# A change to a kernel

A Trainium2 kernel in raw Bass. Each change is traced through the code before it is run; then its result is given, and at the end why.

## The inputs

From the reference program:

~~~python
kernel_name = 'mk_seq_preln_d1_jaxref_r4_00af31'
~~~

The reference program's inputs, by name, type and shape:

~~~text
L0_attn_x: float32 [4, 2048, 256]
L0_attn_Wq: float32 [256, 256]
L0_attn_bq: float32 [256]
L0_attn_Wk: float32 [256, 256]
L0_attn_bk: float32 [256]
L0_attn_Wv: float32 [256, 256]
L0_attn_bv: float32 [256]
L0_attn_Wo: float32 [256, 256]
L0_attn_bo: float32 [256]
L0_ffn_W_r: float32 [256, 256]
L0_ffn_W_k: float32 [256, 256]
L0_ffn_W_v: float32 [256, 256]
L0_ffn_mu_r: float32 [256]
L0_ffn_mu_k: float32 [256]
~~~

## The kernel

This version passes the check below. Parts that the changes do not touch are left out, as marked.

~~~python
from contextlib import ExitStack
import concourse.bass as bass
from concourse import mybir
F32 = mybir.dt.float32
F16 = mybir.dt.float16
I32 = mybir.dt.int32
ALU = mybir.AluOpType
ACT = mybir.ActivationFunctionType
AX = mybir.AxisListType
P = 128
B, N, C, H = 4, 2048, 256, 16
D = C // H
KH = C // P
TB = 512
TT = TB // P
BLOCKS = B * N // TB
BPB = N // TB
G = 4
UNITS = B * H // G
QB = N // TB
ITS = UNITS * QB
CH = N // P
KB = N // TB
PARTS = 2
PAIRS = ((0, 0), (1, 0), (0, 1))
SR = len(PAIRS) * D
MR = SR + PARTS
HALF = P // 2
GP = G // 2
QRING = 4
OUTPUTS = 2 * G
STORES = 4 + 4
GAIN = 2.0 ** 8
SCALE = float(D) ** 0.5 / GAIN
SHIFT_UNIT = 2.0 ** 14
EPS = 1e-5
RSQRT_SEED = float(0x5F3759DF)
DMA = 16
class Steps:
    CREDIT = 2
    def __init__(self, sem, names):
        self.sem, self.names = sem, names
    def start(self, eng):
        eng.sem_inc(self.sem, self.CREDIT * len(self.names))
    def done(self, ins):
        ins.then_inc(self.sem, 1)
    def done_alone(self, eng):
        eng.sem_inc(self.sem, 1)
    def value(self, block, name):
        return (block + self.CREDIT) * len(self.names) + self.names.index(name) + 1
    def wait(self, eng, block, name):
        eng.wait_ge(self.sem, self.value(block, name))
LN_STEPS = ([f"stats{t}" for t in range(TT)] + ["all stats"] + [f"meanvar{t}" for t in range(TT)] +
            ["eps", "shift", "seed"] + [f"newton{n}{s}" for n in range(3) for s in "abc"] +
            [f"norm{t}" for t in range(TT)])
def settle(eng, sem):
    eng.sem_inc(sem, 1)
def layernorm(dve, steps, blk, x, xn, stats, mv, w, ready=None):
    ve, half, y, t, z = (w[:, n, :] for n in range(5))
# ... lines 60 to 78 left out
        steps.done(dve.scalar_tensor_tensor(out=z, in0=t, scalar=-0.5, in1=ve, op0=ALU.mult, op1=ALU.mult))
        steps.wait(dve, blk, f"newton{n}b")
        steps.done(dve.scalar_tensor_tensor(out=y, in0=z, scalar=1.5, in1=y, op0=ALU.add, op1=ALU.mult))
# ... lines 82 to 89 left out
    pool.affine_select(out=ident[:, :], in_=ident[:, :], compare_op=ALU.not_equal, fill=1.0, base=0,
                       pattern=[[-1, P]], channel_multiplier=1).then_inc(sem, 1)
class AttendInputs:
    K_INC, Q_INC, V_INC = DMA * len(PAIRS), DMA * len(PAIRS) * 2, DMA
    def __init__(self, ctx, nc, q_d, k_d, v_d):
        self.q_d, self.k_d, self.v_d = q_d, k_d, v_d
        self.ks = ctx.enter_context(nc.sbuf_tensor("a_ks", [P, 2, GP, N], F16))
        self.qs = ctx.enter_context(nc.sbuf_tensor("a_qs", [P, QRING, GP * TB], F16))
        self.v_in = ctx.enter_context(nc.sbuf_tensor("a_vin", [P, 2, CH, G * D], F32))
        self.s_k = ctx.enter_context(nc.semaphore("a_s_k"))
        self.s_q = ctx.enter_context(nc.semaphore("a_s_q"))
        self.s_v = ctx.enter_context(nc.semaphore("a_s_v"))
        self.s_unit = ctx.enter_context(nc.semaphore("a_s_unit"))
        self.s_wr = [ctx.enter_context(nc.semaphore(f"p_s_wr{s}")) for s in range(2)]
    def set_unit(self, pool):
        for par in range(2):
            pool.memset(self.ks[par * HALF + 32:par * HALF + 64, :, :, :], SHIFT_UNIT).then_inc(self.s_unit, 1)
            pool.wait_ge(self.s_unit, par + 1)
    def load_k(self, sp, piece):
        g = piece % G
        for r, (_, a) in enumerate(PAIRS):
            row = (g % 2) * HALF + r * D
            sp.dma_start(self.ks[row:row + D, (piece // G) % 2, g // 2, :],
                         self.k_d[piece // H, (piece // (H // KH)) % KH, a,
                                  bass.ds((piece % (H // KH)) * D, D), :]).then_inc(self.s_k, DMA)
    def load_q(self, sp, it):
        seq, grp, qb = it // (G * QB), (it // QB) % G, it % QB
        src = self.q_d[seq * QB + qb, grp // 2, :, bass.ds((grp % 2) * G * D, G * D), :].rearrange(
            "a (u e d) t -> a e d u t", e=2, d=D)
        for par in range(2):
            for r, (a, _) in enumerate(PAIRS):
                row = par * HALF + r * D
                sp.dma_start(self.qs[row:row + D, it % QRING, :].rearrange("p (u t) -> p u t", u=GP),
                             src[a, par]).then_inc(self.s_q, DMA)
    def load_v(self, sp, piece):
        c = (piece % G) * (CH // G)
        sp.dma_start(self.v_in[:, (piece // G) % 2, bass.ds(c, CH // G), :],
                     self.v_d[piece // G, :, bass.ds(c, CH // G), :]).then_inc(self.s_v, DMA)
    def first(self, sp, n):
        if n == 0:
            sp.wait_ge(self.s_unit, 2)
        else:
            sp.wait_ge(self.s_k, self.K_INC * n)
            sp.wait_ge(self.s_q, self.Q_INC * min(n, QRING - 1))
            sp.wait_ge(self.s_v, self.V_INC * n)
        self.load_k(sp, n)
        if n < QRING - 1:
            self.load_q(sp, n)
        self.load_v(sp, n)
class MixInputs:
    HH = H // KH
    N_IN = (HH + 2) * KH
    W = H * N // P
    NW = 4 + 3 + 1
    def __init__(self, ctx, nc, x, num_d, den_d, rden_d, bv, woT, bo, wrT, wkT, wvT, mu_r, mu_k):
        def sb(name, shape):
            return ctx.enter_context(nc.sbuf_tensor(name, shape, F32))
        def sem(name):
            return ctx.enter_context(nc.semaphore(name))
        def two(name, shape):
            return [sb(f"m_{name}{s}", shape) for s in range(2)]
        self.x_v = x.rearrange("b (m t p) c -> (b m) p t c", p=P, t=TT)
        self.num_d, self.den_d, self.rden_d = num_d, den_d, rden_d
        self.weights = {"o": woT, "r": wrT, "k": wkT, "v": wvT}
        self.columns = {"bv": bv, "mr": mu_r, "mk": mu_k}
        self.bo = bo
        self.w_sb = {n: sb(f"m_w{n}", [P, KH, C]) for n in "orkv"}
        self.col = {n: sb(f"m_{n}", [P, KH]) for n in ("bv", "mr", "mk")}
        self.bo_sb = sb("m_bo", [P, C])
        self.x_sb = two("x", [P, TT, C])
        self.num, self.rden, self.hT = (two(n, [P, KH, TB]) for n in ("num", "rden", "hT"))
        self.den, self.inv = sb("m_den", [P, B, self.W]), sb("m_inv", [P, B, self.W])
        self.o_sb = sb("a_o", [P, TB])
        self.s_w, self.s_gate, self.s_inv = sem("m_s_w"), sem("m_s_gate"), sem("m_s_inv")
        self.s_den, self.s_rden = ([sem(f"m_s_{n}{seq}") for seq in range(B)] for n in ("den", "rden"))
        self.s_in = [sem(f"m_s_in{s}") for s in range(2)]
        self.s_num = sem("a_s_out")
        self.ln = Steps(sem("m_s_ln"), ["x10", "x11"] + LN_STEPS)
        self.pf = Steps(sem("m_s_pf"), ["proj0", "proj"])
        self.gf = Steps(sem("m_s_gf"), ["h0", "h1", "xb"])
        self.af = Steps(sem("m_s_af"), ["bias0", "bias1"])
    def by_seq(self, t, seq):
        return t[seq].rearrange("h (a w) -> (h a) w", w=self.W)
# ... lines 173 to 213 left out
            self.gf.wait(ac, blk, f"h{k}")
            self.af.done(ac.activation(self.hT[n % 2][:, k, :], self.hT[n % 2][:, k, :], ACT.Identity,
                                       bias=self.col["bv"][:, k:k + 1]))
def stage_project(nc, psum, x, wqT, wkT, wvT, bq, bk, q_d, k_d, v_d, ahead):
    with ExitStack() as ctx:
        def sb(name, shape, dt):
            return ctx.enter_context(nc.sbuf_tensor(name, shape, dt))
        def sem(name):
            return ctx.enter_context(nc.semaphore(name))
# ... lines 223 to 225 left out
        scaled = sb("p_sb", [P, 2 * KH], F32)
# ... lines 227 to 233 left out
        xnT = [sb(f"p_xnT{s}", [P, KH, TB], F32) for s in range(2)]
        full = [sb(f"p_full{s}", [P, 4, TB], F32) for s in range(2)]
        parts = [sb(f"p_parts{s}", [P, 4, PARTS, TB], F16) for s in range(2)]
        v_sb = [sb(f"p_v{s}", [P, TT, C], F32) for s in range(2)]
        stats = sb("p_stats", [P, TT, 6], F32)
        mv = sb("p_mv", [P, TT, 2], F32)
        work = sb("p_work", [P, 5, TT], F32)
        s_w = sem("p_s_w")
        s_id = sem("p_s_id")
        s_sq, s_sum, s_gain = sem("p_s_sq"), sem("p_s_sum"), sem("p_s_gain")
        s_gate = sem("p_s_gate")
        s_x = [sem(f"p_s_x{s}") for s in range(2)]
        s_wr = ahead.s_wr
        jobs = [("q", 0), ("q", 1), ("k", 0), ("k", 1)]
        ln = Steps(sem("p_s_ln"), LN_STEPS)
        pe = Steps(sem("p_s_pe"), [f"{n}{h}" for n, h in jobs] + ["v0", "v1"])
        pt = Steps(sem("p_s_pt"), ["turned0", "turned1"])
        act = Steps(sem("p_s_act"), ["xnT0", "xnT1"])
        av = Steps(sem("p_s_av"), [f"{s}{n}{h}" for n, h in jobs for s in ("full_", "part0_")] + ["v0", "v1"])
        least = Steps(sem("p_s_least"), [f"part1_{n}{h}" for n, h in jobs])
        x_v = x.rearrange("b (m t p) c -> (b m) p t c", p=P, t=TT)
        block = ctx.enter_context(nc.Block())
        @block.sync
        def _(sp):
            def load(s, blk):
                sp.dma_start(x_sb[s][:, :, :], x_v[blk, :, :, :]).then_inc(s_x[s], DMA)
            def store(s, blk):
                av.wait(sp, blk, "v1")
                settle(sp, s_gate)
                seq, tb = blk // BPB, blk % BPB
                for n in range(4):
                    sp.dma_start(v_d[seq * 4 + n, :, bass.ds(tb * TT, TT), :],
                                 v_sb[s][:, :, n * G * D:(n + 1) * G * D]).then_inc(s_wr[s], DMA)
                for j, (n, h) in enumerate(jobs):
                    least.wait(sp, blk, f"part1_{n}{h}")
                    settle(sp, s_gate)
                    dst = (q_d[blk, h] if n == "q" else
                           k_d[seq, h, :, :, bass.ds(tb * TB, TB)])
                    sp.dma_start(dst.rearrange("a p t -> p a t"), parts[s][:, j, :, :]).then_inc(s_wr[s], DMA)
            for s in range(2):
                sp.sem_inc(s_wr[s], DMA)
                load(s, s)
            for n, src in (("q", wqT), ("k", wkT), ("v", wvT)):
                sp.dma_start(w_sb[n][:, :, :], src.rearrange("(k p) n -> p k n", p=P)).then_inc(s_w, DMA)
            for n, src in enumerate((bq, bk)):
                sp.dma_start(bias[:, n * KH:(n + 1) * KH], src).then_inc(s_w, DMA)
            with sp.Fori(0, BLOCKS // 2 - 1) as turn:
                for s in range(2):
                    blk = turn * 2 + s
                    ln.wait(sp, blk, f"norm{TT - 1}")
                    settle(sp, s_gate)
                    load(s, blk + 2)
                    store(s, blk)
            for s in range(2):
                blk = BLOCKS - 2 + s
                av.wait(sp, blk - 1, "v1")
                settle(sp, s_gate)
                ahead.first(sp, s)
                store(s, blk)
        @block.gpsimd
        def _(pool):
            least.start(pool)
            make_identity(pool, ident, s_id)
            pool.memset(ones[:, :], 1.0).then_inc(s_id, 1)
            pool.wait_ge(s_id, 3)
            ahead.set_unit(pool)
            with pool.Fori(0, BLOCKS // 2) as turn:
                for s in range(2):
                    for j, (n, h) in enumerate(jobs):
                        av.wait(pool, turn * 2 + s, f"part0_{n}{h}")
                        least.done(pool.tensor_tensor(parts[s][:, j, 1, :], full[s][:, j, :],
                                                      parts[s][:, j, 0, :], ALU.subtract))
        @block.vector
        def _(dve):
            ln.start(dve)
            def gains():
                square, r, e, u = (ratio[:, n, :] for n in range(4))
                dve.wait_ge(s_w, DMA * 5)
                dve.tensor_tensor(bound[:, :], bias[:, :], bias[:, :], ALU.mult).then_inc(s_gain, 1)
                dve.wait_ge(s_gain, 1)
                dve.wait_ge(s_sum, 1)
                dve.scalar_tensor_tensor(out=bound[:, :], in0=psum[:, 7, 0:2 * KH], scalar=float(C),
                                         in1=bound[:, :], op0=ALU.mult, op1=ALU.add).then_inc(s_gain, 1)
                dve.wait_ge(s_gain, 2)
                dve.tensor_scalar(bound[:, :], bound[:, :], 1e-30, 1e30, ALU.max, ALU.min).then_inc(s_gain, 1)
                dve.wait_ge(s_gain, 3)
                dve.reciprocal(square, bound[:, 0:KH]).then_inc(s_gain, 1)
                dve.wait_ge(s_gain, 4)
                dve.tensor_tensor(r, square, bound[:, KH:2 * KH], ALU.mult).then_inc(s_gain, 1)
                dve.wait_ge(s_gain, 5)
                dve.tensor_scalar(r, r, 1e-36, 1e36, ALU.max, ALU.min).then_inc(s_gain, 1)
                dve.wait_ge(s_gain, 6)
                dve.tensor_scalar(e.bitcast(I32), r.bitcast(I32), 23, None, ALU.logical_shift_right
                                  ).then_inc(s_gain, 1)
                dve.wait_ge(s_gain, 7)
                dve.tensor_scalar(u.bitcast(I32), e.bitcast(I32), 1.0, None, ALU.add).then_inc(s_gain, 1)
                dve.wait_ge(s_gain, 8)
                dve.tensor_scalar(e.bitcast(I32), u.bitcast(I32), 2, None, ALU.logical_shift_right
                                  ).then_inc(s_gain, 1)
                dve.wait_ge(s_gain, 9)
                dve.tensor_scalar(gain[:, 0:KH].bitcast(I32), e.bitcast(I32), 99.0, 2.0 ** 23, ALU.add, ALU.mult
                                  ).then_inc(s_gain, 1)
                dve.tensor_scalar(u.bitcast(I32), e.bitcast(I32), -1.0, 163.0, ALU.mult, ALU.add
                                  ).then_inc(s_gain, 1)
                dve.wait_ge(s_gain, 11)
                dve.tensor_scalar(gain[:, KH:2 * KH].bitcast(I32), u.bitcast(I32), 2.0 ** 23, None, ALU.mult
                                  ).then_inc(s_gain, 1)
                dve.wait_ge(s_gain, 12)
                dve.tensor_tensor(scaled[:, :], bias[:, :], gain[:, :], ALU.mult).then_inc(s_gain, 1)
            def norm(blk, s, turn):
                dve.wait_ge(s_x[s], DMA * (turn + 1))
                layernorm(dve, ln, blk, x_sb[s], xn[s], stats, mv, work)
            def pair(turn, last):
                for s in range(2):
                    blk = turn * 2 + s
                    if not (last and s):
                        norm(blk + 1, 1 - s, turn + s)
            norm(0, 0, 0)
            gains()
            with dve.Fori(0, BLOCKS // 2 - 1) as turn:
                pair(turn, False)
            pair(BLOCKS // 2 - 1, True)
# ... lines 356 to 409 left out
        def _(ac):
            act.start(ac)
            av.start(ac)
            ac.wait_ge(s_w, DMA * 5)
            for n in range(2):
                ac.activation(w_sq[:, n, :, :], w_sb["qk"[n]][:, :, :], ACT.Square).then_inc(s_sq, 1)
            def keep_turned(blk, s):
                for h in range(KH):
                    pt.wait(ac, blk, f"turned{h}")
                    act.done(ac.copy(xnT[s][:, h, :], psum[:, h, :]))
            def keep_v(blk, s, half):
                pe.wait(ac, blk, f"v{half}")
                av.done(ac.copy(v_sb[s][:, 2 * half:2 * half + 2, :].rearrange("p t c -> p (t c)"),
                                psum[:, 6 + half, :]))
            def pair(turn, last):
                for s in range(2):
                    blk = turn * 2 + s
                    ac.wait_ge(s_wr[s], DMA * (STORES * turn + 1))
                    for j, (n, h) in enumerate(jobs):
                        pe.wait(ac, blk, f"{n}{h}")
                        col = "qk".index(n) * KH + h
                        av.done(ac.activation(full[s][:, j, :], psum[:, 2 + j, :], ACT.Identity,
                                              bias=scaled[:, col:col + 1], scale=gain[:, col:col + 1]))
                        av.done(ac.activation(parts[s][:, j, 0, :], psum[:, 2 + j, :], ACT.Identity,
                                              bias=scaled[:, col:col + 1], scale=gain[:, col:col + 1]))
                    keep_v(blk, s, 0)
                    if not (last and s):
                        keep_turned(blk + 1, 1 - s)
                    keep_v(blk, s, 1)
            keep_turned(0, 0)
            ac.wait_ge(s_gain, 13)
            with ac.Fori(0, BLOCKS // 2 - 1) as turn:
                pair(turn, False)
            pair(BLOCKS // 2 - 1, True)
def stage_attend(nc, psum, num_d, den_d, inputs, ahead):
    AHEAD = 5
    LEAD = CH + AHEAD
    STEPS = ITS * CH
    ST, O, RING, NRING = 0, 4, 5, 3
    CHAIN = 4
    TURN_J, TURN_I = 2, 2
    with ExitStack() as ctx:
        def sb(name, shape, dt):
            return ctx.enter_context(nc.sbuf_tensor(name, shape, dt))
        def sem(name):
            return ctx.enter_context(nc.semaphore(name))
        ks, qs, v_in = inputs.ks, inputs.qs, inputs.v_in
        v_st = sb("a_vst", [P, CH, G, 32], F32)
        p_sb = sb("a_p", [P, 2, G, TB], F32)
        o_sb = ahead.o_sb
        ident = sb("a_ident", [P, P], F16)
        mx = sb("a_mx", [P, G * TT, KB], F32)
        m = sb("a_m", [P, G * TT], F32)
        m_parts = sb("a_mparts", [P, PARTS, G * TT], F16)
# ... lines 464 to 466 left out
        s_k, s_q, s_v = inputs.s_k, inputs.s_q, inputs.s_v
        s_vc = sem("a_s_vc")
        s_st = sem("a_s_st")
        s_exp = sem("a_s_exp")
        s_sp = sem("a_s_sp")
        s_mx = sem("a_s_mx")
        s_ch = sem("a_s_ch")
        s_mr = sem("a_s_mr")
        s_pv = sem("a_s_pv")
        s_oe = sem("a_s_oe")
        s_out = ahead.s_num
        K_INC, Q_INC, V_INC = inputs.K_INC, inputs.Q_INC, inputs.V_INC
        M_INC, OUT_INC = DMA * PARTS * 2, DMA * OUTPUTS
        def after(eng, sem, value):
            if value > 0:
                eng.wait_ge(sem, value)
        def turn_at(pit):
            return (pit + 1) * CH + TURN_J
        def slot(j, i):
            turns = (j - TURN_J + (i >= TURN_I)  - 1) // CH if j >= TURN_J else 0
            return 4 * j + i + max(turns, 0)
        def turn_slot(pit):
            return 4 * min(turn_at(pit), STEPS) + (TURN_I if pit + 1 < ITS else 0) + pit
        def bank(n):
            return RING + n % NRING
        def peak_of(j):
            pit, ps = j // CH, j % CH
            return pit, ps // 8, (ps // 2) % TT, ps % 2
        block = ctx.enter_context(nc.Block())
        @block.sync
        def _(sp):
            def rows(it):
                sp.wait_ge(s_mx, turn_slot(it) + 1)
                for a in range(PARTS):
                    for par in range(2):
                        row, src = par * HALF + SR + a, (a * 2 + par) * GP * TT
                        sp.dma_start(qs[row:row + 1, it % QRING, :].rearrange("o (n p) -> o n p", p=P),
                                     m_rows[src:src + GP * TT, :]).then_inc(s_mr, DMA)
            def out(it):
                sp.wait_ge(s_oe, it + 1)
                seq, grp, qb = it // (G * QB), (it // QB) % G, it % QB
                for g in range(G):
                    head, row = grp * G + g, 32 * g
                    sp.dma_start(num_d[bass.ds(head * D, D), bass.ds(seq * N + qb * TB, TB)],
                                 o_sb[row:row + D, :]).then_inc(s_out, DMA)
                    sp.dma_start(den_d[seq, bass.ds(head, 1), bass.ds(qb * TB, TB)],
                                 o_sb[row + D:row + D + 1, :]).then_inc(s_out, DMA)
            def body(it):
                sp.wait_ge(s_st, it * 2 * CH + 1)
                sp.wait_ge(s_vc, (it // QB) * CH + CH)
                if it + G < ITS:
                    inputs.load_k(sp, it + G)
                    inputs.load_v(sp, it + G)
                if it + QRING - 1 < ITS:
                    inputs.load_q(sp, it + QRING - 1)
                if it + 1 < ITS:
                    rows(it + 1)
                sp.wait_ge(s_k, K_INC * min(it + G + 1, ITS))
                sp.wait_ge(s_v, V_INC * min(it + G + 1, ITS))
                sp.wait_ge(s_q, Q_INC * min(it + QRING, ITS))
                out(it)
            sp.sem_inc(s_out, DMA)
            for n in range(2, G):
                inputs.first(sp, n)
            for s in range(2):
                sp.wait_ge(inputs.s_wr[s], DMA * (STORES * (BLOCKS // 2) + 1))
            rows(0)
            for it in range(ITS):
                if it == ITS - 2:
                    ahead.load_constants(sp)
                    for seq in range(B - 1):
                        ahead.load_sums(sp, seq)
                if it == ITS - 1:
                    for seq in range(B - 1):
                        ahead.store_inverse(sp, seq)
                    for n in range(2):
                        sp.wait_ge(ahead.s_rden[0], DMA)
                        ahead.load(sp, n, n)
                body(it)
        @block.gpsimd
        def _(pool):
            ahead.gf.start(pool)
            make_identity(pool, ident, s_id)
            pool.memset(v_st[:, :, :, :], 0.0).then_inc(s_one, 1)
            pool.wait_ge(s_one, 1)
            pool.memset(v_st[:, :, :, D:D + 1], 1.0).then_inc(s_one, 1)
            pool.wait_ge(s_one, 2)
            for u in range(UNITS):
                for c in range(CH):
                    if c % (CH // G) == 0:
                        pool.wait_ge(s_v, V_INC * (u * G + c // (CH // G) + 1))
                    after(pool, s_pv, (u * QB - 1) * CH + c + 1)
                    pool.tensor_copy(v_st[:, c, :, 0:D],
                                     v_in[:, u % 2, c, :].rearrange("p (g d) -> p g d", g=G)).then_inc(s_vc, 1)
            pool.wait_ge(ahead.s_w, DMA * ahead.NW)
            for n in range(2):
                ahead.heads(pool, n, n)
        @block.scalar
        def _(ac):
            ahead.af.start(ac)
            def exp(it, c):
                after(ac, s_pv, it * CH + c - 1)
                for half in range(2):
                    ac.wait_ge(s_st, it * 2 * CH + 2 * c + half + 1)
                    ac.activation(p_sb[:, c % 2, 2 * half:2 * half + 2, :],
                                  psum[:, ST + 2 * half:ST + 2 * half + 2, :], ACT.Exp,
                                  scale=SCALE).then_inc(s_exp, 1)
            def keep_output(it):
                ac.wait_ge(s_pv, it * CH + CH)
                ac.wait_ge(s_out, it * OUT_INC + DMA)
                ac.copy(o_sb[:, :], psum[:, O, :]).then_inc(s_oe, 1)
            for it in range(ITS):
                for c in range(CH):
                    exp(it, c)
                    if c == 0 and it:
                        keep_output(it - 1)
            ac.wait_ge(ahead.s_w, DMA * ahead.NW)
            ahead.add_bias(ac, 0, 0)
            keep_output(ITS - 1)
        @block.vector
        def _(dve):
            def chain(pit, k):
                if k == 0:
                    dve.wait_ge(s_mx, slot(pit * CH + CH - 1, 3) + 1)
                    ins = dve.tensor_reduce(m[:, :], mx[:, :, :], AX.X, ALU.max)
                elif k == 1:
                    dve.wait_ge(s_ch, pit * CHAIN + 1)
                    ins = dve.tensor_scalar(m[:, :], m[:, :], -1.0 / SHIFT_UNIT, None, ALU.mult)
                elif k == 2:
                    dve.wait_ge(s_ch, pit * CHAIN + 2)
                    ins = dve.tensor_copy(m_parts[:, 0, :], m[:, :])
                else:
                    dve.wait_ge(s_ch, pit * CHAIN + 3)
                    ins = dve.tensor_tensor(m_parts[:, 1, :], m[:, :], m_parts[:, 0, :], ALU.subtract)
                ins.then_inc(s_ch, 1)
            def keep_rows(pit):
                n = turn_slot(pit)
                dve.wait_ge(s_sp, n + 1)
                after(dve, s_mr, M_INC * pit)
                dve.tensor_copy(m_rows[:, :], psum[0:PARTS * G * TT, bank(n), 0:P // 2].bitcast(F16)
                                ).then_inc(s_mx, 1)
            ahead.ln.start(dve)
            for j in range(STEPS):
                pit, pair, t, half = peak_of(j)
                for i in range(4):
                    if pit and (j % CH, i) == (TURN_J, TURN_I):
                        keep_rows(pit - 1)
                    n = slot(j, i)
                    if pit and (j % CH, i) == (0, 0):
                        dve.wait_ge(s_ch, (pit - 1) * CHAIN + 1)
                    dve.wait_ge(s_sp, n + 1)
                    par, kb = i % 2, 2 * half + i // 2
                    dve.tensor_reduce(mx[:, (par * GP + pair) * TT + t, kb:kb + 1], psum[:, bank(n), :],
                                      AX.X, ALU.max).then_inc(s_mx, 1)
                    if pit and j % CH == 0 and i < CHAIN - 1:
                        chain(pit - 1, i + 1)
                if j % CH == CH - 1:
                    chain(pit, 0)
            for k in range(1, CHAIN):
                chain(ITS - 1, k)
            keep_rows(ITS - 1)
            for seq in range(B - 1):
                ahead.invert(dve, seq)
        @block.tensor
        def _(te):
            def scores(it, c, pair):
                after(te, s_exp, (it * CH + c - 1) * 2 + pair + 1)
                for par in range(2):
                    row = par * HALF
                    mm = te.matmul(psum[:, ST + 2 * pair + par, :],
                                   ks[row:row + MR, (it // QB) % 2, pair, c * P:(c + 1) * P],
                                   qs[row:row + MR, it % QRING, pair * TB:(pair + 1) * TB], start=True, stop=True)
                mm.then_inc(s_st, 1)
            def peaks(j, i):
                pit, pair, t, half = peak_of(j)
                kb, at = 2 * half + i // 2, pair * TB + t * P
                if pit and (j % CH, i) == (TURN_J, TURN_I):
                    turn(pit - 1)
                after(te, s_mx, slot(j, i + 1) + 1 - NRING)
                for par in range(2):
                    row = par * HALF
                    te.matmul(psum[:, bank(slot(j, i + par)), :], qs[row:row + SR, pit % QRING, at:at + P],
                              ks[row:row + SR, (pit // QB) % 2, pair, kb * TB:(kb + 1) * TB],
                              start=True, stop=True).then_inc(s_sp, 1)
            def turn(pit):
                n = turn_slot(pit)
                te.wait_ge(s_ch, CHAIN * (pit + 1))
                te.wait_ge(s_mx, n + 1 - NRING)
                te.transpose(psum[0:PARTS * G * TT, bank(n), 0:P // 2].bitcast(F16),
                             m_parts[:, :, :].rearrange("p a n -> p (a n)"), ident[:, :]).then_inc(s_sp, 1)
            def loaded(j):
                pit, ps = j // CH, j % CH
                if ps == 0:
                    te.wait_ge(s_q, Q_INC * (pit + 1))
                if pit % QB == 0 and ps in (0, 8):
                    te.wait_ge(s_k, K_INC * (pit + (2 if ps == 0 else 4)))
            def times_v(it, c):
                te.wait_ge(s_exp, (it * CH + c) * 2 + 2)
                te.wait_ge(s_vc, (it // QB) * CH + c + 1)
                if c == 0:
                    after(te, s_oe, it)
                for g in range(G):
                    mm = te.matmul(psum[32 * g:32 * g + 32, O, :], v_st[:, c, g, :],
                                   p_sb[:, c % 2, g, :], start=(c == 0), stop=(c == CH - 1))
                mm.then_inc(s_pv, 1)
            ahead.pf.start(te)
            te.wait_ge(s_id, 2)
# ... lines 674 to 677 left out
            for n in range(STEPS):
                it, c, j = n // CH, n % CH, n + LEAD
                if c == 0:
                    te.wait_ge(s_mr, M_INC * (it + 1))
                scores(it, c, 0)
                if j < STEPS:
                    loaded(j)
                    peaks(j, 0)
                scores(it, c, 1)
                if n:
                    times_v((n - 1) // CH, (n - 1) % CH)
                if j < STEPS:
                    peaks(j, 2)
                if j == turn_at(ITS - 1):
                    turn(ITS - 1)
            times_v(ITS - 1, CH - 1)
def stage_mix(nc, psum, inputs, out):
    with ExitStack() as ctx:
        def sb(name, shape, dt):
            return ctx.enter_context(nc.sbuf_tensor(name, shape, dt))
        def sem(name):
            return ctx.enter_context(nc.semaphore(name))
# ... lines 700 to 714 left out
        s_id, s_gate = sem("m_s_id"), inputs.s_gate
# ... lines 716 to 720 left out
        at = Steps(sem("m_s_at"), ["xT0", "xT1"])
# ... lines 722 to 734 left out
        def uses(blk):
            return blk // 2
        @block.sync
        def _(sp):
            def back(blk, n):
                gb.wait(sp, blk, "y")
                settle(sp, s_gate)
                sp.dma_start(out_v[blk, :, :, :], y[n % 2][:, :, :]).then_inc(s_out[n % 2], DMA)
            for s in range(2):
                sp.sem_inc(s_out[s], DMA)
            def turn(blk, n):
                if there(blk + 3):
                    inputs.load(sp, blk + 3, n + 3)
                back(blk, n)
            sp.wait_ge(inputs.s_num, DMA * (OUTPUTS * ITS + 1))
            inputs.load_sums(sp, B - 1)
            for seq in range(1, B - 1):
                sp.wait_ge(inputs.s_rden[seq], DMA)
            inputs.load(sp, 2, 2)
            inputs.store_inverse(sp, B - 1)
            sp.wait_ge(inputs.s_rden[B - 1], DMA)
            turns(sp, turn)
            for s in range(2):
                sp.wait_ge(s_out[s], DMA * (BLOCKS // 2 + 1))
        @block.gpsimd
        def _(pool):
            gb.start(pool)
            make_identity(pool, ident, s_id)
            def turn(blk, n):
                s = n % 2
                ab.wait(pool, blk, "relu")
                pb_.wait(pool, blk - 1, "v")
                gb.done(pool.tensor_tensor(ka[:, :, :], kr[:, :, :], kr[:, :, :], ALU.mult))
                if there(blk + 2):
                    inputs.heads(pool, blk + 2, n + 2)
                vy.wait(pool, blk, "gated")
                gb.done(pool.tensor_tensor(y[s][:, :, :], y[s][:, :, :], x1[n % BPB][:, :, :], ALU.add))
            turns(pool, turn)
        @block.scalar
        def _(ac):
            for steps in (at, ab):
                steps.start(ac)
            def keep_turned(blk, n):
                for k in range(KH):
                    pf_t.wait(ac, blk, f"turned{k}")
                    vb.wait(ac, blk - 1, "prev")
                    at.done(ac.copy(xT[n % 2][:, k, 1:TB + 1], psum[:, 2 + k, :]))
            def turn(blk, n):
                s = n % 2
                pb_.wait(ac, blk, "k")
                gb.wait(ac, blk - 1, "sq")
                ab.done(ac.activation(kr[:, :, :], psum[:, 4:6, :], ACT.Relu))
                pb_.wait(ac, blk, "r")
                vy.wait(ac, blk - 2, "gated")
                ab.done(ac.activation(gate[s][:, :, :].rearrange("p t c -> p (t c)"),
                                      psum[:, 6:8, :].rearrange("p a c -> p (a c)"), ACT.Sigmoid))
                if there(blk + 1):
                    keep_turned(blk + 1, n + 1)
                if there(blk + 2):
                    inputs.add_bias(ac, blk + 2, n + 2)
            inputs.add_bias(ac, 1, 1)
            keep_turned(0, 0)
            turns(ac, turn)
        @block.vector
        def _(dve):
            for steps in (vb, vy):
                steps.start(dve)
            def front(blk, n):
                s = n % 2
                gf.wait(dve, blk, "xb")
                if n:
                    gb.wait(dve, blk - 3, "y")
                pf_t.wait(dve, blk - 1, "turned1")
                for b in range(2):
                    pf.wait(dve, blk, ("proj0", "proj")[b])
                    ln.done(dve.tensor_tensor(x1[n % BPB][:, 2 * b:2 * b + 2, :].rearrange("p t c -> p (t c)"),
                                              psum[:, b, :],
                                              x_sb[s][:, 2 * b:2 * b + 2, :].rearrange("p t c -> p (t c)"),
                                              ALU.add))
                layernorm(dve, ln, blk, x1[n % BPB], xn, stats, mv, work, ready=["x10", "x10", "x11", "x11"])
                at.wait(dve, blk, "xT1")
                if n % BPB == 0:
                    vb.done(dve.memset(xT[s][:, :, 0:1], 0.0))
                else:
                    vb.done(dve.tensor_copy(xT[s][:, :, 0:1], xT[1 - s][:, :, TB:TB + 1]))
                vb.wait(dve, blk, "prev")
                vb.done(dve.tensor_tensor(diff[:, :, :], xT[s][:, :, 1:TB + 1], xT[s][:, :, 0:TB],
                                          ALU.subtract))
                vb.wait(dve, blk, "diff")
                pb_.wait(dve, blk - 2, "r")
                for name, dst, mu in (("xk", xk, "mk"), ("xr", xr, "mr")):
                    for k in range(KH):
                        vb.done(dve.scalar_tensor_tensor(out=dst[s][:, k, :], in0=diff[:, k, :],
                                                         scalar=col[mu][:, k:k + 1], in1=xT[s][:, k, 0:TB],
                                                         op0=ALU.mult, op1=ALU.add))
            def back(blk, n):
                s = n % 2
                pb_.wait(dve, blk, "v")
                ab.wait(dve, blk, "gate")
                dve.wait_ge(s_out[s], DMA * (uses(blk) + 1))
                vy.done(dve.tensor_tensor(y[s][:, :, :].rearrange("p t c -> p (t c)"),
                                          psum[:, 4:6, :].rearrange("p a c -> p (a c)"),
                                          gate[s][:, :, :].rearrange("p t c -> p (t c)"), ALU.mult))
            def turn(blk, n):
                if there(blk + 1):
                    front(blk + 1, n + 1)
                back(blk, n)
            front(0, 0)
            inputs.invert(dve, B - 1)
            turns(dve, turn)
# ... lines 845 to 885 left out
            def turn(blk, n):
                if there(blk + 1):
                    proj(blk + 1, n + 1)
                products(blk, n)
                if there(blk + 1):
                    turned(blk + 1, n + 1)
                value(blk, n)
# ... lines 893 to 896 left out
def build(nc, a):
    dram = nc.dram_tensor
    q_d = dram("q_parts", (BLOCKS, KH, PARTS, P, TB), F16).ap()
    k_d = dram("k_parts", (B, KH, PARTS, P, N), F16).ap()
    v_d = dram("v_rows", (UNITS, P, CH, G * D), F32).ap()
    num_d = dram("numerators", (C, B * N), F32).ap()
    den_d = dram("denominators", (B, H, N), F32).ap()
    rden_d = dram("inverse_denominators", (B, H, N), F32).ap()
    with ExitStack() as ctx:
        psum = ctx.enter_context(nc.psum_tensor("psum", [P, 8, TB], F32))
        attend_inputs = AttendInputs(ctx, nc, q_d, k_d, v_d)
        mix_inputs = MixInputs(ctx, nc, a["x"], num_d, den_d, rden_d, a["bv"], a["woT"], a["bo"], a["fwrT"],
                               a["fwkT"], a["fwvT"], a["mu_r"], a["mu_k"])
        stage_project(nc, psum, a["x"], a["wqT"], a["wkT"], a["wvT"], a["bq"], a["bk"], q_d, k_d, v_d,
                      attend_inputs)
        stage_attend(nc, psum, num_d, den_d, attend_inputs, mix_inputs)
        stage_mix(nc, psum, mix_inputs, a["out"])
def kernel(L0_attn_x, L0_attn_Wq, L0_attn_bq, L0_attn_Wk, L0_attn_bk, L0_attn_Wv, L0_attn_bv,
# ... lines 915 to 925 left out
    a = {n: nc.dram_tensor(n, w.shape, mybir.dt.from_np(w.dtype), kind="ExternalInput").ap()
         for n, w in arrays.items()}
    a["out"] = nc.dram_tensor("out", (B, N, C), F32, kind="ExternalOutput").ap()
# ... lines 929 to 931 left out
~~~

## The check

Each version is built for the chip and then run in the instruction-level simulator with its race detector on. The run must end, and the outputs must be finite and agree with the reference within bounds. A version can fail by a data race, a semaphore race, a deadlock, NaN or inf, wrong values, a read of memory that it has not written, or a refusal by the build. The simulator fills memory that was never written with NaN and refuses most reads of bytes that still belong to an earlier tile.

## Change 1, to the kernel above

~~~diff
--- before.py
+++ after.py
@@ -29,10 +29,11 @@
 GP = G // 2
 QRING = 4
 OUTPUTS = 2 * G
-STORES = 4 + 4
+STORES = 4 + 4 + 2
 GAIN = 2.0 ** 8
 SCALE = float(D) ** 0.5 / GAIN
 SHIFT_UNIT = 2.0 ** 14
+LEAST = -3.0e38
 EPS = 1e-5
 RSQRT_SEED = float(0x5F3759DF)
 DMA = 16
@@ -90,9 +91,10 @@
     pool.affine_select(out=ident[:, :], in_=ident[:, :], compare_op=ALU.not_equal, fill=1.0, base=0,
                        pattern=[[-1, P]], channel_multiplier=1).then_inc(sem, 1)
 class AttendInputs:
-    K_INC, Q_INC, V_INC = DMA * len(PAIRS), DMA * len(PAIRS) * 2, DMA
-    def __init__(self, ctx, nc, q_d, k_d, v_d):
-        self.q_d, self.k_d, self.v_d = q_d, k_d, v_d
+    K_INC, Q_INC, V_INC = DMA * len(PAIRS) * 2, DMA * len(PAIRS) * 2, DMA
+    def __init__(self, ctx, nc, q_d, k_d, kd_d, v_d):
+        self.q_d, self.k_d, self.kd_d, self.v_d = q_d, k_d, kd_d, v_d
+        self.kd = ctx.enter_context(nc.sbuf_tensor("a_kd", [P, 2, GP, TB], F16))
         self.ks = ctx.enter_context(nc.sbuf_tensor("a_ks", [P, 2, GP, N], F16))
         self.qs = ctx.enter_context(nc.sbuf_tensor("a_qs", [P, QRING, GP * TB], F16))
         self.v_in = ctx.enter_context(nc.sbuf_tensor("a_vin", [P, 2, CH, G * D], F32))
@@ -112,6 +114,9 @@
             sp.dma_start(self.ks[row:row + D, (piece // G) % 2, g // 2, :],
                          self.k_d[piece // H, (piece // (H // KH)) % KH, a,
                                   bass.ds((piece % (H // KH)) * D, D), :]).then_inc(self.s_k, DMA)
+            sp.dma_start(self.kd[row:row + D, (piece // G) % 2, g // 2, :],
+                         self.kd_d[piece // H, (piece // (H // KH)) % KH, a,
+                                   bass.ds((piece % (H // KH)) * D, D), TB:2 * TB]).then_inc(self.s_k, DMA)
     def load_q(self, sp, it):
         seq, grp, qb = it // (G * QB), (it // QB) % G, it % QB
         src = self.q_d[seq * QB + qb, grp // 2, :, bass.ds((grp % 2) * G * D, G * D), :].rearrange(
@@ -214,7 +219,7 @@
             self.gf.wait(ac, blk, f"h{k}")
             self.af.done(ac.activation(self.hT[n % 2][:, k, :], self.hT[n % 2][:, k, :], ACT.Identity,
                                        bias=self.col["bv"][:, k:k + 1]))
-def stage_project(nc, psum, x, wqT, wkT, wvT, bq, bk, q_d, k_d, v_d, ahead):
+def stage_project(nc, psum, x, wqT, wkT, wvT, bq, bk, q_d, k_d, kd_d, v_d, ahead):
     with ExitStack() as ctx:
         def sb(name, shape, dt):
             return ctx.enter_context(nc.sbuf_tensor(name, shape, dt))
@@ -234,6 +239,8 @@
         xnT = [sb(f"p_xnT{s}", [P, KH, TB], F32) for s in range(2)]
         full = [sb(f"p_full{s}", [P, 4, TB], F32) for s in range(2)]
         parts = [sb(f"p_parts{s}", [P, 4, PARTS, TB], F16) for s in range(2)]
+        apart = sb("p_apart", [P, TB // 2], F32)
+        kd_parts = [sb(f"p_kd{s}", [P, KH, PARTS, TB // 2], F16) for s in range(2)]
         v_sb = [sb(f"p_v{s}", [P, TT, C], F32) for s in range(2)]
         stats = sb("p_stats", [P, TT, 6], F32)
         mv = sb("p_mv", [P, TT, 2], F32)
@@ -241,7 +248,7 @@
         s_w = sem("p_s_w")
         s_id = sem("p_s_id")
         s_sq, s_sum, s_gain = sem("p_s_sq"), sem("p_s_sum"), sem("p_s_gain")
-        s_gate = sem("p_s_gate")
+        s_gate, s_settled = sem("p_s_gate"), sem("p_s_settled")
         s_x = [sem(f"p_s_x{s}") for s in range(2)]
         s_wr = ahead.s_wr
         jobs = [("q", 0), ("q", 1), ("k", 0), ("k", 1)]
@@ -250,7 +257,8 @@
         pt = Steps(sem("p_s_pt"), ["turned0", "turned1"])
         act = Steps(sem("p_s_act"), ["xnT0", "xnT1"])
         av = Steps(sem("p_s_av"), [f"{s}{n}{h}" for n, h in jobs for s in ("full_", "part0_")] + ["v0", "v1"])
-        least = Steps(sem("p_s_least"), [f"part1_{n}{h}" for n, h in jobs])
+        least = Steps(sem("p_s_least"), [f"part1_{n}{h}" for n, h in jobs] +
+                      [f"{s}_kd{h}" for h in range(KH) for s in ("apart", "part0", "part1")])
         x_v = x.rearrange("b (m t p) c -> (b m) p t c", p=P, t=TT)
         block = ctx.enter_context(nc.Block())
         @block.sync
@@ -270,6 +278,11 @@
                     dst = (q_d[blk, h] if n == "q" else
                            k_d[seq, h, :, :, bass.ds(tb * TB, TB)])
                     sp.dma_start(dst.rearrange("a p t -> p a t"), parts[s][:, j, :, :]).then_inc(s_wr[s], DMA)
+                for h in range(KH):
+                    least.wait(sp, blk, f"part1_kd{h}")
+                    settle(sp, s_gate)
+                    dst = kd_d[seq, h, :, :, bass.ds(tb * (TB // 2), TB // 2)]
+                    sp.dma_start(dst.rearrange("a p t -> p a t"), kd_parts[s][:, h, :, :]).then_inc(s_wr[s], DMA)
             for s in range(2):
                 sp.sem_inc(s_wr[s], DMA)
                 load(s, s)
@@ -303,6 +316,16 @@
                         av.wait(pool, turn * 2 + s, f"part0_{n}{h}")
                         least.done(pool.tensor_tensor(parts[s][:, j, 1, :], full[s][:, j, :],
                                                       parts[s][:, j, 0, :], ALU.subtract))
+                    for h in range(KH):
+                        least.wait(pool, turn * 2 + s, f"part1_k{KH - 1}" if h == 0 else "part1_kd0")
+                        k = full[s][:, KH + h, :]
+                        least.done(pool.tensor_tensor(apart[:, :], k[:, 0:TB // 2], k[:, TB // 2:TB], ALU.subtract))
+                        least.wait(pool, turn * 2 + s, f"apart_kd{h}")
+                        settle(pool, s_settled)
+                        least.done(pool.tensor_copy(kd_parts[s][:, h, 0, :], apart[:, :]))
+                        least.wait(pool, turn * 2 + s, f"part0_kd{h}")
+                        least.done(pool.tensor_tensor(kd_parts[s][:, h, 1, :], apart[:, :], kd_parts[s][:, h, 0, :],
+                                                      ALU.subtract))
         @block.vector
         def _(dve):
             ln.start(dve)
@@ -447,16 +470,20 @@
     STEPS = ITS * CH
     ST, O, RING, NRING = 0, 4, 5, 3
     CHAIN = 4
+    COPY = 4
+    RESETS = -(-LEAD // CH)
     TURN_J, TURN_I = 2, 2
     with ExitStack() as ctx:
         def sb(name, shape, dt):
             return ctx.enter_context(nc.sbuf_tensor(name, shape, dt))
         def sem(name):
             return ctx.enter_context(nc.semaphore(name))
-        ks, qs, v_in = inputs.ks, inputs.qs, inputs.v_in
+        ks, kd, qs, v_in = inputs.ks, inputs.kd, inputs.qs, inputs.v_in
         v_st = sb("a_vst", [P, CH, G, 32], F32)
         p_sb = sb("a_p", [P, 2, G, TB], F32)
         o_sb = ahead.o_sb
+        copied = sb("a_copied", [P, 2, TB], F32)
+        larger = sb("a_larger", [P, TB], F32)
         ident = sb("a_ident", [P, P], F16)
         mx = sb("a_mx", [P, G * TT, KB], F32)
         m = sb("a_m", [P, G * TT], F32)
@@ -473,6 +500,7 @@
         s_ch = sem("a_s_ch")
         s_mr = sem("a_s_mr")
         s_pv = sem("a_s_pv")
+        s_lg = sem("a_s_lg")
         s_oe = sem("a_s_oe")
         s_out = ahead.s_num
         K_INC, Q_INC, V_INC = inputs.K_INC, inputs.Q_INC, inputs.V_INC
@@ -482,11 +510,21 @@
                 eng.wait_ge(sem, value)
         def turn_at(pit):
             return (pit + 1) * CH + TURN_J
+        def copies(j):
+            return max(-(-(j - LEAD) // COPY), 0)
+        def is_copied(j):
+            return copies(j + 1) > copies(j)
         def slot(j, i):
-            turns = (j - TURN_J + (i >= TURN_I)  - 1) // CH if j >= TURN_J else 0
-            return 4 * j + i + max(turns, 0)
+            turns = max((j - TURN_J + (i >= TURN_I) - 1) // CH, 0)
+            return 4 * j + i - 2 * copies(j) - 2 * is_copied(j) * (i >= 2) + turns
         def turn_slot(pit):
-            return 4 * min(turn_at(pit), STEPS) + (TURN_I if pit + 1 < ITS else 0) + pit
+            return slot(STEPS - 1, 3) + 1 if pit + 1 == ITS else slot(turn_at(pit), TURN_I) - 1
+        def unit(n, pair):
+            return 2 * n + pair + min(copies(n + LEAD + 1), copies(STEPS))
+        def copy_unit(j):
+            return unit(j - LEAD, 0) - 1
+        def pair_of_banks(u):
+            return ST + 2 * (u % 2)
         def bank(n):
             return RING + n % NRING
         def peak_of(j):
@@ -512,7 +550,7 @@
                     sp.dma_start(den_d[seq, bass.ds(head, 1), bass.ds(qb * TB, TB)],
                                  o_sb[row + D:row + D + 1, :]).then_inc(s_out, DMA)
             def body(it):
-                sp.wait_ge(s_st, it * 2 * CH + 1)
+                sp.wait_ge(s_st, unit(it * CH, 0) + 1)
                 sp.wait_ge(s_vc, (it // QB) * CH + CH)
                 if it + G < ITS:
                     inputs.load_k(sp, it + G)
@@ -567,16 +605,26 @@
             def exp(it, c):
                 after(ac, s_pv, it * CH + c - 1)
                 for half in range(2):
-                    ac.wait_ge(s_st, it * 2 * CH + 2 * c + half + 1)
-                    ac.activation(p_sb[:, c % 2, 2 * half:2 * half + 2, :],
-                                  psum[:, ST + 2 * half:ST + 2 * half + 2, :], ACT.Exp,
+                    u = unit(it * CH + c, half)
+                    at = pair_of_banks(u)
+                    ac.wait_ge(s_st, u + 1)
+                    ac.activation(p_sb[:, c % 2, 2 * half:2 * half + 2, :], psum[:, at:at + 2, :], ACT.Exp,
                                   scale=SCALE).then_inc(s_exp, 1)
+            def copy(j):
+                u = copy_unit(j)
+                at = pair_of_banks(u)
+                ac.wait_ge(s_st, u + 1)
+                ac.wait_ge(s_lg, 2 * copies(j) + RESETS)
+                ac.activation(copied[:, :, :], psum[:, at:at + 2, :], ACT.Relu).then_inc(s_exp, 1)
             def keep_output(it):
                 ac.wait_ge(s_pv, it * CH + CH)
                 ac.wait_ge(s_out, it * OUT_INC + DMA)
                 ac.copy(o_sb[:, :], psum[:, O, :]).then_inc(s_oe, 1)
             for it in range(ITS):
                 for c in range(CH):
+                    j = it * CH + c + LEAD
+                    if j < STEPS and is_copied(j):
+                        copy(j)
                     exp(it, c)
                     if c == 0 and it:
                         keep_output(it - 1)
@@ -611,17 +659,31 @@
                 for i in range(4):
                     if pit and (j % CH, i) == (TURN_J, TURN_I):
                         keep_rows(pit - 1)
-                    n = slot(j, i)
                     if pit and (j % CH, i) == (0, 0):
                         dve.wait_ge(s_ch, (pit - 1) * CHAIN + 1)
-                    dve.wait_ge(s_sp, n + 1)
                     par, kb = i % 2, 2 * half + i // 2
-                    dve.tensor_reduce(mx[:, (par * GP + pair) * TT + t, kb:kb + 1], psum[:, bank(n), :],
-                                      AX.X, ALU.max).then_inc(s_mx, 1)
+                    q = (par * GP + pair) * TT + t
+                    n = slot(j, i)
+                    if not is_copied(j):
+                        dve.wait_ge(s_sp, n + 1)
+                        dve.tensor_reduce(mx[:, q, kb:kb + 1], psum[:, bank(n), :], AX.X, ALU.max).then_inc(s_mx, 1)
+                    elif i >= 2:
+                        dve.wait_ge(s_exp, copy_unit(j) + 1)
+                        dve.wait_ge(s_sp, n + 1)
+                        dve.wait_ge(s_lg, 2 * copies(j) + par + RESETS)
+                        dve.tensor_tensor_reduce(out=larger[:, :], in0=psum[:, bank(n), :], in1=copied[:, par, :],
+                                                 scale=1.0, scalar=LEAST, op0=ALU.add, op1=ALU.max,
+                                                 accum_out=mx[:, q, kb - 1:kb]).then_inc(s_mx, 1)
+                        dve.wait_ge(s_mx, n + 1)
+                        dve.sem_inc(s_lg, 1)
                     if pit and j % CH == 0 and i < CHAIN - 1:
                         chain(pit - 1, i + 1)
                 if j % CH == CH - 1:
                     chain(pit, 0)
+                    if pit * CH < LEAD:
+                        dve.wait_ge(s_ch, pit * CHAIN + 1)
+                        dve.memset(mx[:, 0:G * TT:2, KB - 1:KB], LEAST).then_inc(s_lg, 1)
+                        dve.wait_ge(s_lg, RESETS if pit else 1)
             for k in range(1, CHAIN):
                 chain(ITS - 1, k)
             keep_rows(ITS - 1)
@@ -630,10 +692,11 @@
         @block.tensor
         def _(te):
             def scores(it, c, pair):
-                after(te, s_exp, (it * CH + c - 1) * 2 + pair + 1)
+                u = unit(it * CH + c, pair)
+                after(te, s_exp, u - 1)
                 for par in range(2):
                     row = par * HALF
-                    mm = te.matmul(psum[:, ST + 2 * pair + par, :],
+                    mm = te.matmul(psum[:, pair_of_banks(u) + par, :],
                                    ks[row:row + MR, (it // QB) % 2, pair, c * P:(c + 1) * P],
                                    qs[row:row + MR, it % QRING, pair * TB:(pair + 1) * TB], start=True, stop=True)
                 mm.then_inc(s_st, 1)
@@ -642,11 +705,24 @@
                 kb, at = 2 * half + i // 2, pair * TB + t * P
                 if pit and (j % CH, i) == (TURN_J, TURN_I):
                     turn(pit - 1)
+                if is_copied(j) and i == 0:
+                    u = copy_unit(j)
+                    after(te, s_exp, u - 1)
+                    for par in range(2):
+                        row = par * HALF
+                        mm = te.matmul(psum[:, pair_of_banks(u) + par, :], qs[row:row + SR, pit % QRING, at:at + P],
+                                       kd[row:row + SR, (pit // QB) % 2, pair, :], start=True, stop=True)
+                    mm.then_inc(s_st, 1)
+                    return
                 after(te, s_mx, slot(j, i + 1) + 1 - NRING)
                 for par in range(2):
                     row = par * HALF
-                    te.matmul(psum[:, bank(slot(j, i + par)), :], qs[row:row + SR, pit % QRING, at:at + P],
-                              ks[row:row + SR, (pit // QB) % 2, pair, kb * TB:(kb + 1) * TB],
+                    keys = ks[row:row + SR, (pit // QB) % 2, pair, :]
+                    if is_copied(j):
+                        keys = keys.rearrange("p (b e t) -> p b e t", b=KB, e=2)[:, 2:4, 1, :]
+                    else:
+                        keys = keys[:, kb * TB:(kb + 1) * TB]
+                    te.matmul(psum[:, bank(slot(j, i + par)), :], qs[row:row + SR, pit % QRING, at:at + P], keys,
                               start=True, stop=True).then_inc(s_sp, 1)
             def turn(pit):
                 n = turn_slot(pit)
@@ -661,7 +737,7 @@
                 if pit % QB == 0 and ps in (0, 8):
                     te.wait_ge(s_k, K_INC * (pit + (2 if ps == 0 else 4)))
             def times_v(it, c):
-                te.wait_ge(s_exp, (it * CH + c) * 2 + 2)
+                te.wait_ge(s_exp, unit(it * CH + c, 1) + 1)
                 te.wait_ge(s_vc, (it // QB) * CH + c + 1)
                 if c == 0:
                     after(te, s_oe, it)
@@ -679,15 +755,15 @@
                 it, c, j = n // CH, n % CH, n + LEAD
                 if c == 0:
                     te.wait_ge(s_mr, M_INC * (it + 1))
-                scores(it, c, 0)
                 if j < STEPS:
                     loaded(j)
                     peaks(j, 0)
+                scores(it, c, 0)
                 scores(it, c, 1)
+                if j < STEPS:
+                    peaks(j, 2)
                 if n:
                     times_v((n - 1) // CH, (n - 1) % CH)
-                if j < STEPS:
-                    peaks(j, 2)
                 if j == turn_at(ITS - 1):
                     turn(ITS - 1)
             times_v(ITS - 1, CH - 1)
@@ -898,16 +974,17 @@
     dram = nc.dram_tensor
     q_d = dram("q_parts", (BLOCKS, KH, PARTS, P, TB), F16).ap()
     k_d = dram("k_parts", (B, KH, PARTS, P, N), F16).ap()
+    kd_d = dram("k_difference_parts", (B, KH, PARTS, P, N // 2), F16).ap()
     v_d = dram("v_rows", (UNITS, P, CH, G * D), F32).ap()
     num_d = dram("numerators", (C, B * N), F32).ap()
     den_d = dram("denominators", (B, H, N), F32).ap()
     rden_d = dram("inverse_denominators", (B, H, N), F32).ap()
     with ExitStack() as ctx:
         psum = ctx.enter_context(nc.psum_tensor("psum", [P, 8, TB], F32))
-        attend_inputs = AttendInputs(ctx, nc, q_d, k_d, v_d)
+        attend_inputs = AttendInputs(ctx, nc, q_d, k_d, kd_d, v_d)
         mix_inputs = MixInputs(ctx, nc, a["x"], num_d, den_d, rden_d, a["bv"], a["woT"], a["bo"], a["fwrT"],
                                a["fwkT"], a["fwvT"], a["mu_r"], a["mu_k"])
-        stage_project(nc, psum, a["x"], a["wqT"], a["wkT"], a["wvT"], a["bq"], a["bk"], q_d, k_d, v_d,
+        stage_project(nc, psum, a["x"], a["wqT"], a["wkT"], a["wvT"], a["bq"], a["bk"], q_d, k_d, kd_d, v_d,
                       attend_inputs)
         stage_attend(nc, psum, num_d, den_d, attend_inputs, mix_inputs)
         stage_mix(nc, psum, mix_inputs, a["out"])
~~~

### Trace

1. Diff in order.
   - Constants: `STORES` 8→10; `LEAST` added.
   - `AttendInputs`: `K_INC` 48→96; tile `kd` [P,2,2,512] F16; `load_k` adds three DMAs from `kd_d[..., TB:2*TB]` on `s_k`.
   - Project: tiles `apart` and `kd_parts`, semaphore `s_settled`, `least` 4→10 names, SP stores of `kd_parts`, and Pool subtract/copy/subtract per `h`.
   - Attend scope: `COPY=4`, `RESETS`, `copied`, `larger`, `s_lg`, and new `slot`, `turn_slot`, `unit`, `copy_unit`, `pair_of_banks`.
   - SP `body`: `s_st` threshold through `unit`.
   - ACT: `exp` by unit, new `copy(j)` waiting on `s_lg`.
   - DVE: copied steps use `tensor_tensor_reduce`; memset of `mx` column 3 increments `s_lg`.
   - PE: rotating banks 0–3, copied peaks read `kd`, `times_v` threshold, reordered calls.
   - Build: DRAM tensor `kd_d`, passed through.

2. Do the store counts agree? Per block SP issues 4 V stores, 4 job stores and 2 difference stores, which is 10 × 16 on `s_wr[s]`. ACT waits `DMA * (STORES * turn + 1)`: 16, 176, 336. Attend waits 16·(80+1). All match. `first(sp, 0)` at blk 14 follows `av.wait(sp, 13, "v1")`; ACT had then waited `s_wr` at turn 6 for both slots, so stores of blocks 0–11 have landed, and pieces 0–3 read only sequence 0.

3. Pool difference chain. `least` order is q0,q1,k0,k1, apart0, part0_0, part1_0, apart1, part0_1, part1_1; the code issues the same order. `start` adds 20, and the block 0 wait for `part1_k1` is 20+4=24. Each of `apart_kd{h}`, `part0_kd{h}` and `part1_kd0` is waited for before its reader or overwriter. For h=0 of the next block, the wait on that block's `part1_k1` exceeds every count of the block before, so the last read of `apart` is covered. Reuse of `full[s]` and `kd_parts[s]` follows ACT's `s_wr` wait through `av`. Operands are in SBUF, which Pool may use. `s_settled` has no printed waiter. The project side holds.

4. Space. Additions are 4 KiB for `kd`, plus 5 KiB in project, or plus 6 KiB in attend (`copied` 4, `larger` 2). The total cannot be formed exactly, since declarations are left out; the printed tiles stay well below the roughly 208 KiB usable.

5. Do the difference columns name the right keys? `kd_d` column block tb holds first half minus second half of key block tb. Columns 512–1023 are blocks 2 and 3. The ring operand `[:, 2:4, 1, :]` is the second halves of blocks 2 and 3, also 512 columns. Relu(q·(k1−k2)) + q·k2 is max(q·k1, q·k2). The arithmetic is sound. `kd` rows 0–47 and 64–111 are loaded, and `row:row + SR` reads just those.

6. Which steps are copied? CH=16, LEAD=21. `copies(21)` is 0, `copies(22)` is -(-1//4)=1, so `is_copied(21)` is true; then 25, 29, ..., 1021. Offsets ps are 1, 5, 9, 13, all half 1 with t 0 or 2, so q is even. They fill column kb-1=2, while column 3 needs `LEAST`. The memset over `0:G * TT:2` names those even q.

7. Slot numbering. `slot(21,2)` = 84+2-0-2+1 = 85; `slot(21,3)` = 86; `slot(22,0)` = 88-2+1 = 87. Contiguous, as `slot(20,3)` is 84. The first turn is `slot(18,2)-1` = 74, after `slot(18,1)` = 73. At the end, `turn_slot(63)` is `slot(1023,3)+1`. DVE increments `s_mx` once per slot and PE increments `s_sp` once per slot. Ring banks remain 5–7.

8. Unit numbering. Step n=0 has copy unit 0, scores units 1 and 2; n=1 has 3 and 4; n=4 has copy 9, scores 10 and 11. PE reuses a bank pair after `s_exp` ≥ u-1, which is the evacuation of unit u-2. ACT issues copy first, then two exps, the same order. Last copy: n=1000, capped by `copies(STEPS)` = 251. Numbering alone gives no cycle.

9. DVE operand check: `tensor_tensor_reduce` reads one operand from PSUM and one from SBUF. The Trainium skill's PSUM page allows at most one PSUM tensor input for VectorE, so placement is legal.

10. What can raise `s_lg`? Only two lines: the memset after a pass with `pit * CH < LEAD`, and `dve.sem_inc(s_lg, 1)` after a copied reduction. RESETS = -(-21 // 16) = 2. The memsets occur after j=15 (pit 0, 0<21) and after j=31 (pit 1, 16<21).

11. Run the first copy by hand. ACT's first loop trip has it=0, c=0, j=21. `copy(21)` has u=0; PE can supply `s_st` ≥ 1. Then `ac.wait_ge(s_lg, 2 * copies(j) + RESETS)` asks for 0+2 = 2. DVE passes j=15, runs the memset, and `s_lg` is 1; its own wait is for 1 and passes. It continues through j=20. At j=21, i=0 and 1 do nothing; i=2 meets `dve.wait_ge(s_exp, copy_unit(j) + 1)`, which is `s_exp` ≥ 1.

12. Can anything raise `s_exp` to 1 otherwise? Its increments are in `exp` and `copy`, both on ACT. ACT calls `copy(21)` before `exp(0, 0)` and holds there. Can anything raise `s_lg` to 2? The second memset sits after j=31 in DVE's stream, and the first `sem_inc` sits after the reduction of j=21; both are behind DVE's wait. The cycle is closed: ACT needs `s_lg` 2, DVE needs `s_exp` 1.

13. Does PE break it? Unit 1 waits `after(te, s_exp, 0)`, which emits nothing. Unit 2 waits `s_exp` ≥ 1 and stops too. `peaks` never increments either semaphore. The left-out PE prologue is on another engine and, to help, would have to raise a semaphore belonging to ACT or DVE; the printed lines show no such use.

14. Remaining places. After j=31, `s_lg` would already hold contributions from j=21, 25 and 29, so the baseline of 2 does not fit three copied steps inside pass 1 either. That spot lies beyond the stop. `loaded` uses the doubled `K_INC` consistently.

15. Weighing: the project half, addresses and numbering stand up. The stop at the first copied step holds on every schedule, since the second reset it counts comes ten steps later on the engine it blocks. A builder objection to the new reduction is only possible. The forecast is a hang at `copy(21)`.

Verdict before the run: it deadlocks (chance of passing: 3 in 100).

### Result

The version deadlocked.

~~~text
DeadlockException: Deadlock detected!
simulate(): machine quiescent with 38 timeline(s) still parked — deadlock:
  core 0 I-10125: parked on SemWait { wait: SyncWait { sync_type: semaphore, id: 143, ant_name: Some("a_s_exp"), wait_mode: sem_ge_imm, wait_value: Some(1), wait_reg: None }, receive_overhead_ns: 11 }
  core 0 I-1236: parked on SemWait { wait: SyncWait { sync_type: semaphore, id: 145, ant_name: Some("a_s_mx"), wait_mode: sem_ge_imm, wait_value: Some(132), wait_reg: None }, receive_overhead_ns: 0 }
  core 0 I-20057: parked on SemWait { wait: SyncWait { sync_type: semaphore, id: 143, ant_name: Some("a_s_exp"), wait_mode: sem_ge_imm, wait_value: Some(1), wait_reg: None }, receive_overhead_ns: 29 }
  core 0 I-3316: parked on SemWait { wait: SyncWait { sync_type: semaphore, id: 148, ant_name: Some("a_s_pv"), wait_mode: sem_ge_imm, wait_value: Some(49), wait_reg: None }, receive_overhead_ns: 35 }
~~~

## Trying a fix

Steps 10 to 12 found it: the printed `a_s_exp` waits for 1 are the count only ACT's blocked `copy(21)` can supply. `s_lg` thresholds must count resets already made, 1 in pass 1; after `j=31` the total is 8, so the memset's wait for `RESETS` also miscounts.

~~~diff
--- before.py
+++ after.py
@@ -515,4 +515,6 @@
         def is_copied(j):
             return copies(j + 1) > copies(j)
+        def freed(j):
+            return 2 * copies(j) + min(j // CH, RESETS)
         def slot(j, i):
             turns = max((j - TURN_J + (i >= TURN_I) - 1) // CH, 0)
@@ -615,5 +617,5 @@
                 at = pair_of_banks(u)
                 ac.wait_ge(s_st, u + 1)
-                ac.wait_ge(s_lg, 2 * copies(j) + RESETS)
+                ac.wait_ge(s_lg, freed(j))
                 ac.activation(copied[:, :, :], psum[:, at:at + 2, :], ACT.Relu).then_inc(s_exp, 1)
             def keep_output(it):
@@ -671,5 +673,5 @@
                         dve.wait_ge(s_exp, copy_unit(j) + 1)
                         dve.wait_ge(s_sp, n + 1)
-                        dve.wait_ge(s_lg, 2 * copies(j) + par + RESETS)
+                        dve.wait_ge(s_lg, freed(j) + par)
                         dve.tensor_tensor_reduce(out=larger[:, :], in0=psum[:, bank(n), :], in1=copied[:, par, :],
                                                  scale=1.0, scalar=LEAST, op0=ALU.add, op1=ALU.max,
@@ -684,5 +686,5 @@
                         dve.wait_ge(s_ch, pit * CHAIN + 1)
                         dve.memset(mx[:, 0:G * TT:2, KB - 1:KB], LEAST).then_inc(s_lg, 1)
-                        dve.wait_ge(s_lg, RESETS if pit else 1)
+                        dve.wait_ge(s_lg, freed(j + 1))
             for k in range(1, CHAIN):
                 chain(ITS - 1, k)
~~~

The thresholds before `j=21`, 25 and 29 become 1, 3 and 5; the second memset brings the total to 8, which both its own wait and `copy(33)` ask for. Every counted increment precedes its wait in DVE's stream, so the cycle opens and reuse of `copied` and `larger` stays guarded. What remains is risk the hang hid: the new reduction's values, the left-out prologue, or a race later in the attend stage. The printed slot and unit arithmetic argues against these. Chance of passing: 85 in 100.

The patched version passed the check.

The run confirms that `freed(j)` opens the cycle and that 1, 3, 5 and then 8 fit the stream; the patched version was not run on a chip. It cures the fault with no wait beyond those of the change, whose counts alone it alters, and gives up no part of the change. The memset's wait of 8 was not tested apart from the other hunks. With `RESETS` there, that wait would pass on the 7 increments before the second memset. The memset would still be covered: the reductions of `j=33` wait for 8, which counts it, and the next read of `mx` by `chain` comes after `j=47`.

## Why change 1 failed

The deciding rule is in the code: a wait may not count an increment that lies behind it, in its own stream or through a wait of another engine. Before the change DVE's printed attend code had no wait on `s_exp`, and `exp` waited only for `s_pv` and `s_st`, so in these loops ACT and DVE held no direct wait on each other. A chip would hang too (not run), since the overview page of the Trainium skill has engines synchronise only through semaphores.

The trace in hindsight. The forecast was right, by the real cause. Steps 11 and 12 decided it, and both hold. Recounted: slots 74, 85, 86, 87, units 9, 10, 11, and 251 copies all stand.

Step 13 left the PE prologue open; the parked `a_s_exp` waits agree that nothing there helped. Step 4's space total and step 9's operand placement are settled by the build and by the patched version. Step 14's misfit of the baseline with `j=21`, 25 and 29 is a second aspect of the same fault. The patched version lacks it because `freed(j)` counts the resets made so far along with the copied reductions.

To carry over. When a threshold adds a constant for one-off increments to a per-step count, place each of those increments in its engine's stream. Check that each can be reached without first passing a wait that counts it, either on its own engine or through the waits of other engines.
